# A change to a kernel

A Trainium2 kernel in raw Bass. Each change is traced through the code before it is run; then its result is given, and at the end why.

## The inputs

From the reference program:

~~~python
kernel_name = 'mk_recurrent_d1_jaxref_r4_e6d03b'
_drawn_inputs = setup_inputs
def setup_inputs(seed: int=0):
    np.random.seed(seed)
    _w = jnp.asarray
    def _L0_attn_setup():
        import jax, jax.numpy as jnp
        import numpy as np
        B, S, D = (8, 512, 256)
        key = jax.random.key(seed)
        k1, k2, k3, k4 = jax.random.split(key, 4)
        x = jax.random.normal(k1, (B, S, D), dtype=jnp.float32)
        W0 = jax.random.normal(k2, (D, D), dtype=jnp.float32) / jnp.sqrt(jnp.float32(D))
        Wkv = jax.random.normal(k3, (2 * D, D), dtype=jnp.float32) / jnp.sqrt(jnp.float32(D))
        bkv = jax.random.normal(k4, (2 * D,), dtype=jnp.float32) * 0.01
        eta = jnp.float32(0.1)
        return {'x': x, 'W0': W0, 'Wkv': Wkv, 'bkv': bkv, 'eta': eta}
    _L0_attn_in = _L0_attn_setup()
    def _L0_ffn_setup():
        import jax, jax.numpy as jnp
        import numpy as np
        HIDDEN = 256
        NUM_EXPERTS = 16
        TOP_K = 6
        EPS = 1e-10
        key = jax.random.key(seed)
        k1, k2, k3, k4 = jax.random.split(key, 4)
        tokens = jax.random.normal(k1, (4, 512, HIDDEN), dtype=jnp.float32)
        bound = 1.0 / np.sqrt(HIDDEN)
        router_w = jax.random.uniform(k2, (NUM_EXPERTS, HIDDEN), jnp.float32, -bound, bound)
        router_b = jax.random.uniform(k3, (NUM_EXPERTS,), jnp.float32, -bound, bound)
        expert_w = jax.random.normal(k4, (NUM_EXPERTS, HIDDEN, HIDDEN), dtype=jnp.float32) / np.sqrt(HIDDEN)
        return {'tokens': tokens, 'router_w': router_w, 'router_b': router_b, 'expert_w': expert_w}
    _L0_ffn_in = _L0_ffn_setup()
    _d = {'L0_attn_x': _L0_attn_in['x'], 'L0_attn_W0': _L0_attn_in['W0'], 'L0_attn_Wkv': _L0_attn_in['Wkv'], 'L0_attn_bkv': _L0_attn_in['bkv'], 'L0_attn_eta': _L0_attn_in['eta'], 'L0_ffn_router_w': _L0_ffn_in['router_w'], 'L0_ffn_router_b': _L0_ffn_in['router_b'], 'L0_ffn_expert_w': _L0_ffn_in['expert_w']}
    _x0 = _d['L0_attn_x']
    _d['L0_attn_x'] = jax.random.normal(jax.random.fold_in(jax.random.key(seed), 1), (8, 1024, 256), dtype=_x0.dtype)
    del _x0
    return _d
def setup_inputs(seed=0):
    import zlib
    import numpy as np
    out = dict(_drawn_inputs(seed))
    spreads = {}
    factors = {'L0_attn_bkv': 200.0}
    for name, (base, spread) in spreads.items():
        noise = np.random.default_rng([zlib.crc32(name.encode()), seed]).standard_normal(out[name].shape)
        drawn = base * np.exp(spread * noise) if base else spread * noise
        out[name] = jnp.asarray(drawn.astype(out[name].dtype))
    for name, factor in factors.items():
        out[name] = (out[name] * factor).astype(out[name].dtype)
    return out
~~~

## The kernel

This version passes the check below. Parts that the changes do not touch are left out, as marked.

~~~python
import concourse.bass as bass
from concourse import mybir
from contextlib import ExitStack
FP32 = mybir.dt.float32
FP16 = mybir.dt.float16
FP32R = mybir.dt.float32r
INT32 = mybir.dt.int32
ALU = mybir.AluOpType
ACT = mybir.ActivationFunctionType
AX = mybir.AxisListType
ALL_ADD = bass.bass_isa.ReduceOp.add
P = 128
BATCH, STEPS, D = 8, 1024, 256
CHUNK_STEPS = P // BATCH
CHUNKS = STEPS // CHUNK_STEPS
HALVES = D // P
EXPERTS, TOP_K = 16, 6
GROUPS = EXPERTS // 2
EXPERT_BANKS = 4
LN_EPS, EPS = 1e-5, 1e-10
# ... lines 21 to 27 stand in the diff
ACT_GROUPS = (1, 5)
DVE_GROUPS = tuple(g for g in range(GROUPS) if g not in ACT_GROUPS)
ZS = 2 * len(DVE_GROUPS)
PS = 2 * len(ACT_GROUPS)
MAGIC = 0x5F3759DF
EXPONENT = 0x7F800000
def program(nc, x_in, w0t_in, wvr_in, expert_in, b_in, rb_in, eta_in, out):
    ctx = ExitStack()
    with ctx:
# ... lines 37 to 40 left out
        def sem(name):
            return ctx.enter_context(nc.semaphore(name))
        x_all = sb("x_all", [P, CHUNKS, D])
        w_raw = sb("w_raw", [P, HALVES, EXPERTS, D])
        w_hi = sb("w_hi", [P, HALVES, EXPERTS, D], FP16)
        w_lo = sb("w_lo", [P, HALVES, EXPERTS, D], FP16)
        vr_raw = sb("vr_raw", [P, HALVES, VR])
        vr_hi = sb("vr_hi", [P, HALVES, VR], FP16)
        vr_lo = sb("vr_lo", [P, HALVES, VR], FP16)
        state = sb("state", [P, HALVES, D])
# ... lines 51 to 54 left out
        ident = sb("ident", [P, P])
# ... lines 56 to 58 left out
        squares_p = sb("squares_p", [P, 2 + W_LOTS])
        squares_all = sb("squares_all", [P, 2 + W_LOTS])
# ... lines 61 to 66 left out
        scale = sb("scale", [P, 2 + W_LOTS])
        unscale = sb("unscale", [P, 2 + W_LOTS])
        un_e = sb("un_e", [P, EXPERTS])
        q = sb("q", [P, 1])
        half_unq = sb("half_unq", [P, 1])
# ... lines 72 to 92 left out
        s3 = sb("s3", [P, P])
        s2 = sb("s2", [P, P])
        s1 = sb("s1", [P, P])
        s0 = sb("s0", [P, P])
# ... lines 97 to 102 left out
        state_hi = sb("state_hi", [P, HALVES, D], FP32R)
# ... lines 104 to 116 left out
        sel = sb("sel", [P, 2, EXPERTS])
# ... lines 118 to 123 left out
        factor = sb("factor", [P, 2, 1])
        gate = sb("gate", [P, 2, EXPERTS])
# ... lines 126 to 143 left out
        vr_loaded = sem("vr_loaded")
        w_loaded = [sem(f"w_loaded{n}") for n in range(W_LOTS)]
        stored = sem("stored")
        const_ready = sem("const_ready")
        mask_scaled = sem("mask_scaled")
        squares_ready = sem("squares_ready")
        all_ready = sem("all_ready")
        scale_ready = sem("scale_ready")
        hi_ready = sem("hi_ready")
        lo_ready = sem("lo_ready")
        setup_step = sem("setup_step")
        setup_pool = sem("setup_pool")
        state_ready = sem("state_ready")
        state_high = sem("state_high")
# ... lines 158 to 166 left out
        transposed = sem("transposed")
        xh_ready = sem("xh_ready")
        xt_ready = sem("xt_ready")
        xl_ready = sem("xl_ready")
        vr_done = sem("vr_done")
        v_ready = sem("v_ready")
        route = sem("route")
        ex_ready = sem("ex_ready")
        gram_done = sem("gram_done")
        n1_ready = sem("n1_ready")
        p2_done = sem("p2_done")
        n2_ready = sem("n2_ready")
        p4_done = sem("p4_done")
        n4_ready = sem("n4_ready")
        p8_done = sem("p8_done")
        s3_ready = sem("s3_ready")
        s2_done = sem("s2_done")
        s2_ready = sem("s2_ready")
        s1_done = sem("s1_done")
        s1_ready = sem("s1_ready")
        s0_done = sem("s0_done")
        s0_ready = sem("s0_ready")
# ... lines 189 to 205 left out
        def past(k, n):
            return not isinstance(k, int) or k >= n
        def in_loop(eng, body):
            for k in range(FIRST):
                body(k, k % 2)
            with eng.Fori(0, (CHUNKS - FIRST - LAST) // 2) as pair:
                for r in range(2):
                    body(2 * pair + (FIRST + r), r)
            for k in range(CHUNKS - LAST, CHUNKS):
# ... lines 215 to 224 stand in the diff
            with sp.Fori(0, CHUNKS) as k:
                sp.wait_ge(out_ready, k + 1)
                sp.dma_start(out[:, k, :], x_all[:, k, :]).then_inc(stored, 16)
            sp.wait_ge(stored, 16 * CHUNKS)
        @block.gpsimd
        def _(pool):
            nc.gpsimd.memset(ident[:], 0.0).then_inc(setup_pool, 1)
# ... lines 232 to 234 left out
            nc.gpsimd.affine_select(out=ident[:], in_=ident[:], compare_op=ALU.not_equal, fill=1.0, base=0,
                                    pattern=[[-1, P]], channel_multiplier=1).then_inc(const_ready, 1)
            low3 = lower[:].rearrange("p (j r) -> p j r", r=BATCH)
            upp3 = upper[:].rearrange("p (j r) -> p j r", r=BATCH)
            nc.gpsimd.affine_select(out=low3, in_=low3, compare_op=ALU.is_ge, fill=0.0, base=-BATCH,
                                    pattern=[[-BATCH, CHUNK_STEPS], [0, BATCH]],
                                    channel_multiplier=1).then_inc(const_ready, 1)
            nc.gpsimd.affine_select(out=upp3, in_=upp3, compare_op=ALU.is_ge, fill=0.0, base=-1,
                                    pattern=[[BATCH, CHUNK_STEPS], [0, BATCH]],
                                    channel_multiplier=-1).then_inc(const_ready, 1)
            nc.gpsimd.memset(ones[:], 1.0).then_inc(const_ready, 1)
            nc.gpsimd.memset(neg_half[:], -0.5).then_inc(const_ready, 1)
            nc.gpsimd.memset(three_halves[:], 1.5).then_inc(const_ready, 1)
# ... lines 248 to 261 stand in the diff
                    nc.gpsimd.tensor_tensor(b, a, nvh[:, r, :], ALU.mult).then_inc(newton, 1)
                    pool.wait_ge(newton, base + (4 * n + 3))
                    nc.gpsimd.tensor_tensor(c, b, three_halves[:], ALU.add).then_inc(newton, 1)
                    pool.wait_ge(newton, base + (4 * n + 4))
                    if n == 2 and past(k, 2):
                        pool.wait_ge(xn_ready, k - 1)
                    nc.gpsimd.tensor_tensor(rs[n + 1][:, r, :], guess, c, ALU.mult).then_inc(newton, 1)
                    if n < 2:
# ... lines 270 to 282 stand in the diff
                pool.wait_ge(part_sum, 3 * (k + 1))
                pool.wait_ge(z_sum, 2 * k + 1)
                if past(k, 2):
                    pool.wait_ge(th_ready, k - 1)
                nc.gpsimd.tensor_tensor(z[:, r, :], zeo[:], parts[:], ALU.add).then_inc(z_sum, 1)
            def silu_of(k, r):
                pool.wait_ge(th_ready, k + 1)
                nc.gpsimd.tensor_tensor(zt[:], z[:, r, :], th[:, r, :], ALU.mult).then_inc(zt_ready, 1)
                pool.wait_ge(zt_ready, k + 1)
                if past(k, 2):
                    pool.wait_ge(sg_ready, k - 1)
                nc.gpsimd.tensor_tensor(silu2[:, r, :], z[:, r, :], zt[:], ALU.add).then_inc(silu_ready, 1)
            def low_rows(k, r):
                pool.wait_ge(rows_high, k + 1)
                nc.gpsimd.tensor_tensor(xn_lo[:], xn[:, r, :], xn_hi[:].bitcast(FP32),
                                        ALU.subtract).then_inc(rows_low, 1)
            def result(k, r):
                pool.wait_ge(sg_ready, k + 1)
                nc.gpsimd.tensor_tensor(x_all[:, k, :], sg[:, r, :], x_all[:, k, :],
# ... lines 302 to 307 stand in the diff
                pool.wait_ge(err_ready, k + 1)
                pool.wait_ge(v_ready, k + 1)
                if past(k, 2):
                    pool.wait_ge(sg_ready, k - 1)
                nc.gpsimd.tensor_tensor(y[:, r, :], err[:, r, :], v[:, r, :], ALU.add).then_inc(y_ready, 1)
                pool.wait_ge(part_step, PS * k + 2)
                if past(k, 1):
                    pool.wait_ge(part_sum, 3 * k)
                nc.gpsimd.tensor_tensor(psum01[:], part[:, r, 0, :], part[:, r, 1, :],
                                        ALU.add).then_inc(part_sum, 1)
                if past(k, 1):
                    result(k - 1, 1 - r)
                if exists(k + 3):
                    newton_steps(k + 3, 1 - r)
                pool.wait_ge(part_step, PS * k + 4)
                nc.gpsimd.tensor_tensor(psum23[:], part[:, r, 2, :], part[:, r, 3, :],
                                        ALU.add).then_inc(part_sum, 1)
                pool.wait_ge(part_sum, 3 * k + 2)
                if past(k, 1):
                    pool.wait_ge(z_sum, 2 * k)
                nc.gpsimd.tensor_tensor(parts[:], psum01[:], psum23[:], ALU.add).then_inc(part_sum, 1)
            in_loop(pool, body)
        @block.scalar
        def _(act):
            act.dma_start(vr_raw[:], wvr_in).then_inc(vr_loaded, 16)
            act.dma_start(state[:], w0t_in).then_inc(small_loaded, 16)
# ... lines 334 to 342 stand in the diff
                    act.wait_ge(group_done[EXPERT_BANKS - 1], 2 * (k - 1))
                nc.scalar.activation(xt_hi[:, r, :, :], t_bank[:, :, 0:P], ACT.Copy,
                                     scale=X_SCALE).then_inc(xh_ready, 1)
            def transposed_out(k):
                if past(k, 1):
                    act.wait_ge(gram_done, k)
                nc.scalar.activation(xt[:], t_bank[:, :, 0:P], ACT.Copy).then_inc(xt_ready, 1)
            def tx_out(k, r):
                act.wait_ge(tx_done, k + 1)
                if past(k, 1):
                    act.wait_ge(err_ready, k)
                nc.scalar.activation(tx_hi[:], mem_bank[:, 0:D].rearrange("p (h t) -> p h t", h=HALVES), ACT.Copy)
                nc.scalar.activation(neg_t1[:], mem_bank[:, D:D + 1], ACT.Copy, scale=-1.0).then_inc(tx_ready, 1)
            def high_rows(k, r):
                if past(k, 1):
# ... lines 358 to 364 left out
            def high_state(k):
                act.wait_ge(state_ready, k + 1)
                nc.scalar.activation(state_hi[:], state[:], ACT.Copy).then_inc(state_high, 1)
            def group(k, r, n):
                g = ACT_GROUPS[n]
                bank = g % EXPERT_BANKS
                act.wait_ge(group_done[bank], 2 * k + (g // EXPERT_BANKS + 1))
                if n == 0:
                    act.wait_ge(route, ROUTE * (k + 1))
                    if past(k, 2):
                        act.wait_ge(part_sum, 3 * (k - 1))
                for j in range(2):
                    e = 2 * g + j
                    nc.scalar.activation(part[:, r, 2 * n + j, :], e_bank[bank][:, j * D:(j + 1) * D], ACT.Copy,
                                         scale=gate[:, r, e:e + 1]).then_inc(part_step, 1)
            def squares(k):
                act.wait_ge(p2_done, k + 1)
                nc.scalar.activation(n2[:, 0:P - 16], inv_bank[:, 0, 0:P - 16], ACT.Copy)
                nc.scalar.activation(n2t[:, 16:P], inv_bank[:, 1, 16:P], ACT.Copy).then_inc(n2_ready, 1)
            def fourths(k):
                act.wait_ge(p4_done, k + 1)
                nc.scalar.activation(n4[:, 0:P - 32], inv_bank[:, 0, 0:P - 32], ACT.Copy)
                nc.scalar.activation(n4t[:, 64:P], inv_bank[:, 1, 64:P], ACT.Copy).then_inc(n4_ready, 1)
            def exponent(k, r):
                act.wait_ge(route, ROUTE * k + 3)
                nc.scalar.activation(ex[:, r, 0:EXPERTS], logit[:, r, :], ACT.Exp, bias=neg_max[:, r, :],
                                     accum_out=ex_sum[:, r, :]).then_inc(ex_ready, 1)
            def tanh_of(k, r):
                act.wait_ge(z_sum, 2 * (k + 1))
                if past(k, 2):
                    act.wait_ge(silu_ready, k - 1)
                nc.scalar.activation(th[:, r, :], z[:, r, :], ACT.Tanh, scale=0.5).then_inc(th_ready, 1)
            def lot_squares(n):
                act.wait_ge(w_loaded[n], 16)
                lot = slice(n * LOT, (n + 1) * LOT)
                nc.scalar.activation(w_lo[:, :, lot, :].rearrange("p h e d -> p h (e d)"),
# ... lines 401 to 407 stand in the diff
                                     scale=scale[:, 2 + n:3 + n]).then_inc(hi_ready, 1)
            act.wait_ge(vr_loaded, 16)
            nc.scalar.activation(vr_lo[:, :, 0:D], vr_raw[:, :, 0:D], ACT.Square,
# ... lines 411 to 430 stand in the diff
                tx_out(k, r)
                if exists(k + 1):
# ... lines 433 to 443 stand in the diff
                if exists(k + 1):
                    squares(k + 1)
                    exponent(k + 1, 1 - r)
                high_state(k)
                if exists(k + 1):
                    fourths(k + 1)
                group(k, r, 1)
            in_loop(act, body)
            last = CHUNKS - 1
            tanh_of(last, last % 2)
        @block.vector
        def _(dve):
            def stats_waits(k):
                dve.wait_ge(x_loaded, 16 if isinstance(k, int) and k < HEAD else 16 * (k - (HEAD - 2)))
            def stats_first(k, r):
                nc.vector.bn_stats(stats[:, r, :], x_all[:, k, :]).then_inc(stat_step, 1)
            def stats_second_waits(k):
                if past(k, 2):
# ... lines 462 to 465 left out
            def guess_of(k, r):
                base = STAT * k
                dve.wait_ge(stat_step, base + 2)
                nc.vector.tensor_scalar(vare[:, r, :], mv[:, r, 1:2], LN_EPS, None, ALU.add).then_inc(stat_step, 1)
# ... lines 470 to 473 left out
                nc.vector.tensor_scalar(rs[0][:, r, :].bitcast(INT32), half_bits[:, r, :], -1.0, float(MAGIC),
                                        ALU.mult, ALU.add).then_inc(stat_step, 1)
            def stats_of(k, r):
                stats_waits(k)
                stats_first(k, r)
                stats_second_waits(k)
                stats_second(k, r)
                guess_of(k, r)
            def normalize(k, r):
                dve.wait_ge(newton, NEWTON * (k + 1))
                if past(k, 2):
                    dve.wait_ge(grad_done, k - 1)
                nc.vector.tensor_scalar(xn[:, r, :], x_all[:, k, :], mv[:, r, 0:1], rs[3][:, r, :],
                                        ALU.subtract, ALU.mult).then_inc(xn_ready, 1)
            steps = [0]
            def link(ins):
                steps[0] += 1
# ... lines 491 to 497 stand in the diff
                                             ALU.logical_shift_right))
                link(nc.vector.tensor_scalar(shifted[:, c], halved[:, c], float(129 << 22), None, ALU.add))
                link(nc.vector.tensor_scalar(power[:, c].bitcast(INT32), shifted[:, c], EXPONENT, None,
                                             ALU.bitwise_and))
                link(nc.vector.reciprocal(rpower[:, c], power[:, c]))
                link(nc.vector.tensor_scalar(unscale[:, c], power[:, c], 1.0 / (W_TOP * X_SCALE), None, ALU.mult))
                nc.vector.tensor_scalar(scale[:, c], rpower[:, c], W_TOP, None, ALU.mult).then_inc(scale_ready, 1)
            def lot_low(n):
                lot = slice(n * LOT, (n + 1) * LOT)
                dve.wait_ge(hi_ready, 3 + n)
                nc.vector.scalar_tensor_tensor(
                    out=w_lo[:, :, lot, :].rearrange("p h e d -> p h (e d)"),
                    in0=w_raw[:, :, lot, :].rearrange("p h e d -> p h (e d)"), scalar=scale[:, 2 + n:3 + n],
                    in1=w_hi[:, :, lot, :].rearrange("p h e d -> p h (e d)"), op0=ALU.mult,
                    op1=ALU.subtract).then_inc(lo_ready, 1)
            def low_parts(k, r):
                dve.wait_ge(xh_ready, k + 1)
                if past(k, 1):
                    dve.wait_ge(group_done[EXPERT_BANKS - 1], 2 * (k - 1)) if past(k, 2) else None
                dve.wait_ge(xt_ready, k + 1)
                nc.vector.scalar_tensor_tensor(out=xt_lo[:, r, :, :], in0=t_bank[:, :, 0:P], scalar=X_SCALE,
                                               in1=xt_hi[:, r, :, :], op0=ALU.mult,
                                               op1=ALU.subtract).then_inc(xl_ready, 1)
            def gram_out(k):
                dve.wait_ge(gram_done, k + 1)
                nc.vector.tensor_tensor(n1[:], inv_bank[:, 0, :], lower[:], ALU.mult)
                nc.vector.tensor_tensor(n1t[:], inv_bank[:, 0, :], upper[:], ALU.mult).then_inc(n1_ready, 1)
# ... lines 525 to 539 left out
            def top_gates(k, r):
                base = ROUTE * k
                nc.vector.max(top_e[:, r, :], ex[:, r, 0:EXPERTS]).then_inc(route, 1)
                dve.wait_ge(route, base + 4)
                nc.vector.memset(top_e[:, r, TOP_K:8], -1.0).then_inc(route, 1)
                dve.wait_ge(route, base + 5)
                nc.vector.tensor_scalar(ex_eps[:, r, :], ex_sum[:, r, :], EPS, None, ALU.mult).then_inc(route, 1)
                nc.vector.match_replace(rest[:, r, :], top_e[:, r, :], ex[:, r, :], 0.0).then_inc(route, 1)
                dve.wait_ge(route, base + 7)
                nc.vector.scalar_tensor_tensor(out=sel[:, r, :], in0=ex[:, r, 0:EXPERTS], scalar=1.0,
                                               in1=rest[:, r, 0:EXPERTS], op0=ALU.mult, op1=ALU.subtract,
                                               accum_out=sel_sum[:, r, :]).then_inc(route, 1)
            def gates_norm(k, r):
                base = ROUTE * k
                dve.wait_ge(route, base + 8)
                nc.vector.tensor_tensor(denom[:, r, :], ex_eps[:, r, :], sel_sum[:, r, :], ALU.add).then_inc(route, 1)
                dve.wait_ge(route, base + 9)
                nc.vector.reciprocal(rdenom[:, r, :], denom[:, r, :]).then_inc(route, 1)
                dve.wait_ge(route, base + 10)
                nc.vector.tensor_scalar(acc[:, r, :], sel_sum[:, r, :], rdenom[:, r, :], EPS, ALU.mult,
                                        ALU.max).then_inc(route, 1)
                nc.vector.tensor_scalar(eps_term[:, r, :], sel_sum[:, r, :], rdenom[:, r, :], EPS, ALU.mult,
                                        ALU.mult).then_inc(route, 1)
            def gates_scaled(k, r):
                base = ROUTE * k
                dve.wait_ge(route, base + 11)
                nc.vector.reciprocal(racc[:, r, :], acc[:, r, :]).then_inc(route, 1)
                dve.wait_ge(route, base + 13)
                nc.vector.tensor_tensor(factor[:, r, :], rdenom[:, r, :], racc[:, r, :], ALU.mult).then_inc(route, 1)
                dve.wait_ge(route, base + 14)
                if past(k, 2):
                    dve.wait_ge(part_step, PS * (k - 1))
                nc.vector.scalar_tensor_tensor(out=gate[:, r, :], in0=sel[:, r, :], scalar=factor[:, r, :],
                                               in1=un_e[:], op0=ALU.mult, op1=ALU.mult).then_inc(route, 1)
            def identity_plus_eighth(k):
                dve.wait_ge(p8_done, k + 1)
                nc.vector.tensor_tensor(s3[:, 64:P], inv_bank[:, 0, 64:P], ident[:, 64:P], ALU.add).then_inc(s3_ready, 1)
            def add_product(k, done, dst, src, first, op, ready):
                dve.wait_ge(done, k + 1)
                nc.vector.tensor_tensor(dst[:, first:P], src[:, first:P], inv_bank[:, 0, first:P], op).then_inc(ready, 1)
            def low_tx(k):
                dve.wait_ge(tx_ready, k + 1)
                nc.vector.tensor_tensor(tx_lo[:], mem_bank[:, 0:D].rearrange("p (h t) -> p h t", h=HALVES),
                                        tx_hi[:].bitcast(FP32), ALU.subtract).then_inc(tx_low, 1)
            def low_err(k, r):
                dve.wait_ge(err_high, k + 1)
                nc.vector.tensor_tensor(err_lo[:], err[:, r, :], err_hi[:].bitcast(FP32),
                                        ALU.subtract).then_inc(err_low, 1)
            def low_state(k):
                dve.wait_ge(state_high, k + 1)
                nc.vector.tensor_tensor(state_lo[:], state[:], state_hi[:].bitcast(FP32),
                                        ALU.subtract).then_inc(state_low, 1)
            def err_out(k, r):
                dve.wait_ge(err_done, k + 1)
                dve.wait_ge(tx_ready, k + 1)
                if past(k, 2):
                    dve.wait_ge(y_ready, k - 1)
                nc.vector.scalar_tensor_tensor(out=err[:, r, :], in0=b_row[:], scalar=neg_t1[:], in1=mem_bank[:, 0:D],
                                               op0=ALU.mult, op1=ALU.add).then_inc(err_ready, 1)
            def update(k):
                dve.wait_ge(grad_done, k + 1)
                flat = state[:].rearrange("p h e -> p (h e)")
                nc.vector.scalar_tensor_tensor(out=flat, in0=mem_bank[:], scalar=neg_c[:], in1=flat,
                                               op0=ALU.mult, op1=ALU.add).then_inc(state_ready, 1)
            def group(k, r, n):
                g = DVE_GROUPS[n]
                bank = g % EXPERT_BANKS
                base = ZS * k
                dve.wait_ge(group_done[bank], 2 * k + (g // EXPERT_BANKS + 1))
                if n == 0:
                    dve.wait_ge(route, ROUTE * (k + 1))
                    if past(k, 2):
                        dve.wait_ge(z_sum, 2 * (k - 1))
                for j in range(2):
                    e = 2 * g + j
                    src = e_bank[bank][:, j * D:(j + 1) * D]
                    if n == 0:
                        nc.vector.tensor_scalar(zacc[:, r, j, :], src, gate[:, r, e:e + 1],
                                                None if j else eps_term[:, r, :], ALU.mult,
                                                ALU.bypass if j else ALU.add).then_inc(z_step, 1)
                    else:
                        dve.wait_ge(z_step, base + (2 * n + j - 1))
                        nc.vector.scalar_tensor_tensor(out=zacc[:, r, j, :], in0=src, scalar=gate[:, r, e:e + 1],
                                                       in1=zacc[:, r, j, :], op0=ALU.mult,
                                                       op1=ALU.add).then_inc(z_step, 1)
            def gated(k, r):
                dve.wait_ge(silu_ready, k + 1)
                dve.wait_ge(y_ready, k + 1)
                if past(k, 2):
                    dve.wait_ge(out_ready, k - 1)
                nc.vector.scalar_tensor_tensor(out=sg[:, r, :], in0=silu2[:, r, :], scalar=half_unq[:],
# ... lines 631 to 684 stand in the diff
                if nxt:
                    logits_out(k + 1, 1 - r)
                low_err(k, r)
                if nxt:
                    top_logit_waits(k + 1)
                    gram_out(k + 1)
                    top_logit(k + 1, 1 - r)
                if nnn:
# ... lines 693 to 699 stand in the diff
                    guess_of(k + 3, 1 - r)
                group(k, r, 1)
# ... lines 702 to 708 stand in the diff
                group(k, r, 2)
                if nn:
                    normalize(k + 2, r)
                if nxt:
# ... lines 713 to 719 stand in the diff
                    add_product(k + 1, s1_done, s1, s2, 16, ALU.add, s1_ready)
                    gates_norm(k + 1, 1 - r)
                group(k, r, 4)
                if nxt:
                    add_product(k + 1, s0_done, s0, s1, 8, ALU.subtract, s0_ready)
                    gates_scaled(k + 1, 1 - r)
                group(k, r, 5)
# ... lines 727 to 730 left out
            nc.vector.tensor_tensor(zeo[:], zacc[:, r, 0, :], zacc[:, r, 1, :], ALU.add).then_inc(z_sum, 1)
            dve.wait_ge(part_sum, 3 * (k + 1))
            dve.wait_ge(z_sum, 2 * k + 1)
            nc.vector.tensor_tensor(z[:, r, :], zeo[:], parts[:], ALU.add).then_inc(z_sum, 1)
            dve.wait_ge(th_ready, k + 1)
            dve.wait_ge(z_sum, 2 * k + 2)
            nc.vector.scalar_tensor_tensor(out=silu2[:, r, :], in0=th[:, r, :], scalar=1.0, in1=z[:, r, :],
                                           op0=ALU.add, op1=ALU.mult).then_inc(silu_ready, 1)
# ... lines 739 to 741 left out
            nc.vector.tensor_tensor(x_all[:, k, :], sg[:, r, :], x_all[:, k, :], ALU.add).then_inc(out_ready, 1)
        @block.tensor
        def _(pe):
            def transposes(k, r):
# ... lines 746 to 748 left out
                for h in range(HALVES):
                    last = nc.tensor.transpose(t_bank[:, h, 0:P], xn[:, r, h * P:(h + 1) * P], ident[:])
                last.then_inc(transposed, 1)
            def split_product(dst, r, hi, lo):
# ... lines 753 to 755 left out
                for h in range(HALVES):
                    last = nc.tensor.matmul(dst, xt_lo[:, r, h, :], hi(h), start=False, stop=(h == HALVES - 1))
# ... lines 758 to 764 left out
            def gram(k):
                pe.wait_ge(xt_ready, k + 1)
                for h in range(HALVES):
                    last = nc.tensor.matmul(inv_bank[:, 0, :], xt[:, h, :], xt[:, h, :], start=(h == 0),
                                            stop=(h == HALVES - 1))
                last.then_inc(gram_done, 1)
            def squares(k):
                pe.wait_ge(n1_ready, k + 1)
                nc.tensor.matmul(inv_bank[:, 0, 0:P - 16], n1t[:], n1[:, 0:P - 16], start=True, stop=True)
                nc.tensor.matmul(inv_bank[:, 1, 16:P], n1[:], n1t[:, 16:P], start=True, stop=True).then_inc(p2_done, 1)
            def fourths(k):
                pe.wait_ge(n2_ready, k + 1)
                nc.tensor.matmul(inv_bank[:, 0, 0:P - 32], n2t[:], n2[:, 0:P - 32], start=True, stop=True)
                nc.tensor.matmul(inv_bank[:, 1, 64:P], n2[:], n2t[:, 64:P], start=True, stop=True).then_inc(p4_done, 1)
# ... lines 779 to 793 left out
            def errors(k):
# ... lines 795 to 799 left out
                for h in range(HALVES):
                    nc.tensor.matmul(dst, tx_hi[:, h, :], state_hi[:, h, :], start=(h == 0), stop=False)
                    nc.tensor.matmul(dst, tx_hi[:, h, :], state_lo[:, h, :], start=False, stop=False)
                    last = nc.tensor.matmul(dst, tx_lo[:, h, :], state_hi[:, h, :], start=False,
                                            stop=(h == HALVES - 1))
                last.then_inc(err_done, 1)
            def gradient(k):
# ... lines 807 to 810 left out
                for h in range(HALVES):
                    dst, rows = mem_bank[:, h * D:(h + 1) * D], slice(h * P, (h + 1) * P)
                    nc.tensor.matmul(dst, xn_hi[:, rows], err_hi[:], start=True, stop=False)
                    nc.tensor.matmul(dst, xn_hi[:, rows], err_lo[:], start=False, stop=False)
                    last = nc.tensor.matmul(dst, xn_lo[:, rows], err_hi[:], start=False, stop=True)
                last.then_inc(grad_done, 1)
            def experts(k, r, g):
                bank = g % EXPERT_BANKS
                if isinstance(k, int) and k == 0 and g < EXPERT_BANKS:
# ... lines 820 to 824 left out
                    n = DVE_GROUPS.index((g - EXPERT_BANKS) % GROUPS)
                    pe.wait_ge(z_step, ZS * (k if g >= EXPERT_BANKS else k - 1) + 2 * (n + 1))
                if isinstance(k, int) and k == 0:
                    pe.wait_ge(hi_ready, 3 + 2 * g // LOT)
# ... lines 829 to 841 stand in the diff
            product(0, s2_ready, n2, s2, 16, s1_done)
            product(0, s1_ready, n1, s1, 8, s0_done)
            def body(k, r):
# ... lines 845 to 850 left out
                if more:
                    values_and_logits(k + 1, 1 - r)
                    gram(k + 1)
                experts(k, r, 1)
                gradient(k)
                if more:
                    squares(k + 1)
                experts(k, r, 2)
                if more:
                    fourths(k + 1)
# ... lines 861 to 864 left out
                if more:
                    product(k + 1, s3_ready, n4, s3, 32, s2_done)
# ... lines 867 to 902 left out
~~~

## The check

Each version is built for the chip and then run in the instruction-level simulator with its race detector on. The run must end, and the outputs must be finite and agree with the reference within bounds. A version can fail by a data race, a semaphore race, a deadlock, NaN or inf, wrong values, a read of memory that it has not written, or a refusal by the build. The simulator fills memory that was never written with NaN and refuses most reads of bytes that still belong to an earlier tile.

## Change 1, to the kernel above

~~~diff
--- before.py
+++ after.py
@@ -21,7 +21,8 @@
 VR = D + EXPERTS
 X_SCALE = 256.0
 W_TOP = 16384.0
-W_LOTS = 4
+W_LOTS = 8
+FIRST_LOTS = 2
 LOT = EXPERTS // W_LOTS
 HEAD = 3
 FIRST, LAST = 2, 4
@@ -215,10 +216,16 @@
                 body(k, k % 2)
         def exists(k):
             return not isinstance(k, int) or k < CHUNKS
+        def load_lot(eng, n):
+            lot = slice(n * LOT, (n + 1) * LOT)
+            eng.dma_start(w_raw[:, :, lot, :], expert_in[:, :, lot, :]).then_inc(w_loaded[n], 16)
         block = ctx.enter_context(nc.Block())
         @block.sync
         def _(sp):
             sp.dma_start(x_all[:, 0:HEAD, :], x_in[:, 0:HEAD, :]).then_inc(x_loaded, 16)
+            sp.wait_ge(vr_loaded, 16)
+            for n in range(FIRST_LOTS, W_LOTS):
+                load_lot(sp, n)
             with sp.Fori(HEAD, CHUNKS) as k:
                 sp.wait_ge(x_loaded, 16 * (k - (HEAD - 1)))
                 sp.dma_start(x_all[:, k, :], x_in[:, k, :]).then_inc(x_loaded, 16)
@@ -248,14 +255,17 @@
             nc.gpsimd.memset(ex[:], -1.0).then_inc(const_ready, 1)
             for t in (n2, n2t, n4, n4t):
                 nc.gpsimd.memset(t[:], 0.0).then_inc(const_ready, 1)
-            pool.wait_ge(const_ready, 1)
-            for t in (s3, s2, s1, s0):
-                nc.gpsimd.tensor_copy(t[:], ident[:]).then_inc(const_ready, 1)
+            def all_squares(first, last):
+                pool.wait_ge(squares_ready, last)
+                nc.gpsimd.partition_all_reduce(squares_all[:, first:last], squares_p[:, first:last], P,
+                                               ALL_ADD).then_inc(all_ready, 1)
             def newton_steps(k, r):
                 pool.wait_ge(stat_step, STAT * (k + 1))
                 base = NEWTON * k
                 nc.gpsimd.tensor_tensor(nvh[:, r, :], vare[:, r, :], neg_half[:], ALU.mult).then_inc(newton, 1)
                 for n in range(3):
+                    if isinstance(k, int) and k == 0 and n == 2:
+                        all_squares(0, 2)
                     guess, a, b, c = rs[n][:, r, :], nt_a[:, r, n:n + 1], nt_b[:, r, n:n + 1], nt_c[:, r, n:n + 1]
                     nc.gpsimd.tensor_tensor(a, guess, guess, ALU.mult).then_inc(newton, 1)
                     pool.wait_ge(newton, base + (4 * n + 2))
@@ -270,13 +280,14 @@
                         pool.wait_ge(newton, base + (4 * n + 5))
             pool.wait_ge(const_ready, 7)
             newton_steps(0, 0)
+            pool.wait_ge(const_ready, 1)
+            for t in (s3, s2, s1, s0):
+                nc.gpsimd.tensor_copy(t[:], ident[:]).then_inc(const_ready, 1)
+            all_squares(2, 4)
             newton_steps(1, 1)
-            for n in range(2 + W_LOTS):
-                pool.wait_ge(squares_ready, n + 1)
-                nc.gpsimd.partition_all_reduce(squares_all[:, n:n + 1], squares_p[:, n:n + 1], P,
-                                               ALL_ADD).then_inc(all_ready, 1)
-                if n == 2:
-                    newton_steps(2, 0)
+            all_squares(4, 6)
+            newton_steps(2, 0)
+            all_squares(6, 8)
             def z_total(k, r):
                 pool.wait_ge(z_step, ZS * (k + 1))
                 nc.gpsimd.tensor_tensor(zeo[:], zacc[:, r, 0, :], zacc[:, r, 1, :], ALU.add).then_inc(z_sum, 1)
@@ -302,6 +313,8 @@
                                         ALU.add).then_inc(out_ready, 1)
             def body(k, r):
                 low_rows(k, r)
+                if not past(k, 1):
+                    all_squares(8, 10)
                 if past(k, 1):
                     z_total(k - 1, 1 - r)
                     silu_of(k - 1, 1 - r)
@@ -334,9 +347,8 @@
             act.dma_start(b_row[:], b_in.broadcast_to([P, D])).then_inc(small_loaded, 16)
             act.dma_start(rb_row[:], rb_in.broadcast_to([P, EXPERTS])).then_inc(small_loaded, 16)
             act.dma_start(eta[:], eta_in.broadcast_to([P, 1])).then_inc(small_loaded, 16)
-            for n in range(W_LOTS):
-                act.dma_start(w_raw[:, :, n * LOT:(n + 1) * LOT, :],
-                              expert_in[:, :, n * LOT:(n + 1) * LOT, :]).then_inc(w_loaded[n], 16)
+            for n in range(FIRST_LOTS):
+                load_lot(act, n)
             def high_parts(k, r):
                 act.wait_ge(transposed, k + 1)
                 if past(k, 2):
@@ -401,7 +413,7 @@
                                      w_raw[:, :, lot, :].rearrange("p h e d -> p h (e d)"), ACT.Square,
                                      accum_out=squares_p[:, 2 + n:3 + n]).then_inc(squares_ready, 1)
             def lot_high(n):
-                act.wait_ge(scale_ready, 2)
+                act.wait_ge(scale_ready, 2 + n // 2)
                 lot = slice(n * LOT, (n + 1) * LOT)
                 nc.scalar.activation(w_hi[:, :, lot, :].rearrange("p h e d -> p h (e d)"),
                                      w_raw[:, :, lot, :].rearrange("p h e d -> p h (e d)"), ACT.Copy,
@@ -411,20 +423,24 @@
                                  accum_out=squares_p[:, 0:1]).then_inc(squares_ready, 1)
             nc.scalar.activation(vr_lo[:, :, D:VR], vr_raw[:, :, D:VR], ACT.Square,
                                  accum_out=squares_p[:, 1:2]).then_inc(squares_ready, 1)
-            lot_squares(0)
             act.wait_ge(scale_ready, 1)
             nc.scalar.activation(vr_hi[:, :, 0:D], vr_raw[:, :, 0:D], ACT.Copy, scale=scale[:, 0:1]).then_inc(hi_ready, 1)
             nc.scalar.activation(vr_hi[:, :, D:VR], vr_raw[:, :, D:VR], ACT.Copy,
                                  scale=scale[:, 1:2]).then_inc(hi_ready, 1)
-            act.wait_ge(const_ready, 15)
             high_parts(0, 0)
             transposed_out(0)
-            for n in range(1, W_LOTS):
-                lot_squares(n)
+            lot_squares(0)
+            lot_squares(1)
+            act.wait_ge(const_ready, 11)
             squares(0)
+            lot_squares(2)
+            fourths(0)
             exponent(0, 0)
-            fourths(0)
             lot_high(0)
+            lot_squares(3)
+            lot_high(1)
+            lot_squares(4)
+            lot_squares(5)
             def body(k, r):
                 if exists(k + 1):
                     high_parts(k + 1, 1 - r)
@@ -433,11 +449,16 @@
                     transposed_out(k + 1)
                 high_rows(k, r)
                 if not past(k, 1):
-                    lot_high(1)
+                    lot_high(2)
+                    lot_squares(6)
                 high_err(k, r)
                 if not past(k, 1):
-                    lot_high(2)
+                    lot_squares(7)
                     lot_high(3)
+                    lot_high(4)
+                    lot_high(5)
+                    lot_high(6)
+                    lot_high(7)
                 if past(k, 1):
                     tanh_of(k - 1, 1 - r)
                 group(k, r, 0)
@@ -491,7 +512,7 @@
                 ins.then_inc(setup_step, 1)
                 dve.wait_ge(setup_step, steps[0])
             def scales_of(first, last):
-                dve.wait_ge(all_ready, last)
+                dve.wait_ge(all_ready, last // 2)
                 c = slice(first, last)
                 link(nc.vector.tensor_scalar(clamped[:, c], squares_all[:, c], 2.0 ** -40, None, ALU.max))
                 link(nc.vector.tensor_scalar(halved[:, c], clamped[:, c].bitcast(INT32), 1, None,
@@ -631,54 +652,58 @@
                                                in1=y[:, r, :], op0=ALU.mult, op1=ALU.mult).then_inc(sg_ready, 1)
             for k in range(2):
                 stats_of(k, k)
-            for k in range(2):
-                normalize(k, k)
-            stats_of(2, 0)
             dve.wait_ge(small_loaded, 64)
             link(nc.vector.tensor_scalar(neg_c[:], eta[:], -2.0 / (BATCH * D), None, ALU.mult))
             dve.wait_ge(const_ready, 3)
             link(nc.vector.tensor_scalar(c_pos[:], neg_c[:], -1.0, None, ALU.mult))
+            scales_of(0, 2)
+            normalize(0, 0)
+            link(nc.vector.tensor_scalar(q[:], scale[:, 0:1], X_SCALE, None, ALU.mult))
+            nc.vector.tensor_scalar(half_unq[:], unscale[:, 0:1], 0.5, None, ALU.mult)
             nc.vector.tensor_scalar(lower[:], lower[:], c_pos[:], None, ALU.mult).then_inc(mask_scaled, 1)
             nc.vector.tensor_scalar(upper[:], upper[:], c_pos[:], None, ALU.mult).then_inc(mask_scaled, 1)
-            dve.wait_ge(vr_loaded, 16)
-            link(nc.vector.tensor_tensor(state[:], state[:], vr_raw[:, :, 0:D], ALU.subtract))
-            scales_of(0, 2)
             for n, c in ((0, slice(0, D)), (1, slice(D, VR))):
                 dve.wait_ge(hi_ready, n + 1)
                 nc.vector.scalar_tensor_tensor(out=vr_lo[:, :, c], in0=vr_raw[:, :, c], scalar=scale[:, n:n + 1],
                                                in1=vr_hi[:, :, c], op0=ALU.mult, op1=ALU.subtract).then_inc(lo_ready, 1)
-            link(nc.vector.tensor_scalar(q[:], scale[:, 0:1], X_SCALE, None, ALU.mult))
-            nc.vector.tensor_scalar(half_unq[:], unscale[:, 0:1], 0.5, None, ALU.mult)
+            low_parts(0, 0)
             nc.vector.tensor_scalar(b_row[:], b_row[:], q[:], None, ALU.mult).then_inc(setup_step, 1)
             steps[0] += 1
-            link(nc.vector.tensor_scalar(state[:], state[:], q[:], None, ALU.mult))
-            nc.vector.tensor_copy(state_hi[:], state[:]).then_inc(state_high, 1)
-            low_state(0)
+            b_scaled = steps[0]
             dve.wait_ge(mask_scaled, 2)
-            dve.wait_ge(const_ready, 15)
-            low_parts(0, 0)
+            gram_out(0)
+            link(nc.vector.tensor_tensor(state[:], state[:], vr_raw[:, :, 0:D], ALU.subtract))
+            dve.wait_ge(setup_step, b_scaled)
             logits_out(0, 0)
             top_logit_waits(0)
-            gram_out(0)
+            link(nc.vector.tensor_scalar(state[:], state[:], q[:], None, ALU.mult))
             top_logit(0, 0)
-            scales_of(2, 2 + W_LOTS)
-            link(nc.vector.tensor_copy(un_e[:].rearrange("p (n e) -> p n e", e=LOT),
-                                       unscale[:, 2:2 + W_LOTS].unsqueeze(2).broadcast_to([P, W_LOTS, LOT])))
+            nc.vector.tensor_copy(state_hi[:], state[:]).then_inc(state_high, 1)
+            scales_of(2, 4)
+            low_state(0)
             dve.wait_ge(ex_ready, 1)
+            dve.wait_ge(const_ready, 15)
+            identity_plus_eighth(0)
             top_gates(0, 0)
-            identity_plus_eighth(0)
+            normalize(1, 1)
+            add_product(0, s2_done, s2, s3, 32, ALU.add, s2_ready)
+            lot_low(0)
+            add_product(0, s1_done, s1, s2, 16, ALU.add, s1_ready)
             gates_norm(0, 0)
-            add_product(0, s2_done, s2, s3, 32, ALU.add, s2_ready)
-            gates_scaled(0, 0)
-            add_product(0, s1_done, s1, s2, 16, ALU.add, s1_ready)
-            lot_low(0)
+            stats_of(2, 0)
+            scales_of(4, 6)
             add_product(0, s0_done, s0, s1, 8, ALU.subtract, s0_ready)
+            lot_low(1)
+            scales_of(6, 8)
             def body(k, r):
                 nxt, nn, nnn = exists(k + 1), exists(k + 2), exists(k + 3)
                 low_tx(k)
                 if nxt:
                     low_parts(k + 1, 1 - r)
-                group(k, r, 0)
+                if past(k, 1):
+                    group(k, r, 0)
+                else:
+                    lot_low(2)
                 err_out(k, r)
                 if nnn:
                     stats_waits(k + 3)
@@ -693,7 +718,12 @@
                     stats_first(k + 3, 1 - r)
                     stats_second_waits(k + 3)
                 if not past(k, 1):
-                    lot_low(1)
+                    lot_low(3)
+                    scales_of(8, 10)
+                    link(nc.vector.tensor_copy(un_e[:].rearrange("p (n e) -> p n e", e=LOT),
+                                               unscale[:, 2:2 + W_LOTS].unsqueeze(2).broadcast_to([P, W_LOTS, LOT])))
+                    gates_scaled(k, r)
+                    group(k, r, 0)
                 update(k)
                 if nnn:
                     stats_second(k + 3, 1 - r)
@@ -702,7 +732,7 @@
                 if past(k, 1):
                     gated(k - 1, 1 - r)
                 else:
-                    lot_low(2)
+                    lot_low(4)
                 low_state(k + 1)
                 if nxt:
                     identity_plus_eighth(k + 1)
@@ -713,7 +743,9 @@
                     add_product(k + 1, s2_done, s2, s3, 32, ALU.add, s2_ready)
                     dve.wait_ge(ex_ready, k + 2)
                 if not past(k, 1):
-                    lot_low(3)
+                    lot_low(5)
+                    lot_low(6)
+                    lot_low(7)
                 group(k, r, 3)
                 if nxt:
                     top_gates(k + 1, 1 - r)
@@ -829,13 +861,13 @@
                     pe.wait_ge(lo_ready, 3 + 2 * g // LOT)
                 split_product(e_bank[bank][:], r, lambda h: w_hi[:, h, 2 * g:2 * g + 2, :],
                               lambda h: w_lo[:, h, 2 * g:2 * g + 2, :]).then_inc(group_done[bank], 1)
-            pe.wait_ge(const_ready, 15)
+            pe.wait_ge(const_ready, 1)
             transposes(0, 0)
+            gram(0)
+            squares(0)
             pe.wait_ge(hi_ready, 2)
             pe.wait_ge(lo_ready, 2)
             values_and_logits(0, 0)
-            gram(0)
-            squares(0)
             fourths(0)
             eighth(0)
             product(0, s3_ready, n4, s3, 32, s2_done)
~~~

### Trace

1. The hunks in order.
- Constants: `W_LOTS` 4 to 8, so `LOT` = 2; `FIRST_LOTS` = 2. `squares_p`, `scale` and `unscale` become 10 columns wide.
- `load_lot`: lots 0 and 1 load from the scalar queue, lots 2 to 7 from sync after `vr_loaded`.
- Pool: the `s3..s0` copies move behind `newton_steps(0, 0)`; `all_squares` reduces column pairs, the last pair in body 0.
- Scalar: `lot_high` waits `scale_ready` 2 + n // 2; the setup is reordered, and lots 2 to 7 are scaled in body 0.
- Vector: `scales_of` waits `all_ready` `last // 2`; the setup is reordered; `un_e`, `gates_scaled(0)` and the first `group(0, 0, 0)` move into body 0.
- Tensor: the first wait is `const_ready` 1; `gram(0)` and `squares(0)` go ahead of `values_and_logits(0, 0)`.

2. Loads. Each `w_loaded[n]` still receives one 16, with a semaphore per lot, and `lot_squares(n)` waits for its own. The sync queue waits `vr_loaded` 16, which the scalar queue's first DMA supplies. Every lot is waited for under its own name.

3. `const_ready` counts. The ident, lower and upper selects make 3, `ones`, `neg_half` and `three_halves` 6, `ex` 7, the four zeroed tiles 11, and the four copies 15. Scalar waits 11 before writing `n2`, `n4` and `ex`. Vector waits 15 before `identity_plus_eighth(0)`, and tensor's 1 covers `ident`. The moved waits cover what follows them.

4. Reductions. `squares_ready` is 1 and 2 for the vr parts and 3 + n for lot n. The pairs wait 2, 4, 6, 8 and 10, so `all_ready` runs 1 to 5. `scales_of(0,2)` waits 1 and `scales_of(8,10)` waits 5. `lot_high(7)` waits `scale_ready` 2 + 3 = 5, and `lot_high(0)` waits 2. Each scale column is written before its reader.

5. Does the setup jam? `normalize(0, 0)` needs Pool's Newton steps for chunk 0, which contain `all_squares(0, 2)`; that needs only the two vr squares, the first compute in scalar's setup. `scales_of(2, 4)` needs `squares_ready` 4, lots 0 and 1, placed after `transposed_out(0)`, which follows `normalize(0, 0)`. `normalize(1, 1)` needs Newton 1, after `all_squares(2, 4)`. `scales_of(4, 6)` needs lot 3's squares, ahead of `lot_high(1)`; `lot_high(0)` before them needs `scale_ready` 2, already issued. `scales_of(6, 8)` needs lots 4 and 5. No cycle appears in the setup.

6. Was a load wait lost with `dve.wait_ge(vr_loaded, 16)`? The first vector read of `vr_raw` now follows `scales_of(0, 2)`; its chain runs through `all_ready`, `squares_ready` and scalar's wait on `vr_loaded`, so the data has landed. `b_row` is scaled and then waited for with `b_scaled` before `logits_out`.

7. Experts. With `LOT` = 2, `3 + 2 * g // LOT` is 3 + g, and group g uses lot g. `hi_ready` and `lo_ready` reach 3 + n in lot order, so the tensor waits match. Lot 2 in body 0: `lot_low(2)` waits `hi_ready` 5, from `lot_high(2)` behind `high_rows(0)`, whose `scale_ready` 3 came in the setup.

8. The route counter for one chunk. `top_gates` increments with the max and then waits base + 4, so three increments come before it, as `exponent`'s wait `ROUTE * k + 3` also says. Next come memset 5, `ex_eps` 6, `match_replace` 7, `sel` 8, `denom` 9, `rdenom` 10, `acc` 11, `eps_term` 12, `racc` 13, `factor` 14, `gate` 15. The waits base + 7, 9, 10, 13 and 14 fit this count. So `ROUTE` is 15, and the first three belong to `logits_out` and `top_logit`.

9. Does the move of `gates_scaled(0)` keep that order? The setup now ends with `gates_norm(0, 0)`, leaving `route` at 12. In body 0, the vector queue runs `logits_out(k + 1, 1 - r)`, `low_err`, `top_logit_waits(k + 1)`, `gram_out(k + 1)` and `top_logit(k + 1, 1 - r)`, all for chunk 1 with base 15. Only further down, after `lot_low(3)` and `scales_of(8, 10)`, does it reach `gates_scaled(k, r)`, which carries increments 13, 14 and 15 of chunk 0. Before the change these three were made in the setup, and in later trips `gates_scaled(k + 1)` still comes in body k, ahead of `logits_out(k + 2)`.

10. What chunk 1's logit steps wait for. The bodies of `logits_out`, `top_logit_waits` and `top_logit` are left out. Their three increments are a chain: logits, their maximum, its negative. The Trainium skill's Vector page says that DRAIN does not make a same-engine read-after-write safe, so a dependent step needs a semaphore wait, and the counter for these steps is `route` with base 15. The smallest such wait would be 16. Even if all three of chunk 1's increments were issued, `route` could stand at no more than 12 + 3 = 15 at that point. The missing three are on the same in-order vector queue, behind the wait. Vector would then stop in body 0 for ever, with scalar and tensor following.

11. And if the unseen waits used another counter? Then `route` would be 15 before `gates_scaled(0)` begins. Its waits for base + 13 and base + 14 would be met without `racc` and `factor`, and `group` on scalar, waiting `ROUTE * (k + 1)` = 15, could read `gate` before it is written. That branch is a race on `racc`, `factor` and `gate`. Both branches break; the printed lines alone establish the overtaking.

12. Remaining places. `all_squares(8, 10)` in Pool's body 0 follows `low_rows(0)`; it waits `squares_ready` 10, from `lot_squares(7)` behind `high_err(0)`, which needs `err_out(0)`, issued before the stuck point. It closes. The new two-column scale slices are plain vector operands.

13. Weighing. Setup, loads, reductions and lots hold up. The fault is the relocation of `gates_scaled(0)` behind chunk 1's logit steps while both share the cumulative `route`. The likeliest first symptom is a vector wait of 16 or more that only later vector instructions could satisfy, on every schedule. A data race is the second possibility, if the unseen waits are not on `route`. The forecast is a hang.

Verdict before the run: it deadlocks (chance of passing: 4 in 100).

### Result

The version failed with a data race.

~~~text
RaceCondition: Single-core race (core 0)
READ(scale) without proper synchronization with prior op WRITE(scale) which is DVE instruction #19, but this READ is only synchronized with DVE instructions through #18.
Prior Instruction I-1067 : DVE TensorScalarPtr wait:S[setup_step]>=8 out=[dt.float32@scale_set:[[10, 128], [1, 2]]] in=[dt.float32@rpower_set:[[10, 128], [1, 2]], 16384] op0=AluOpType.mult reverse0=False op1=AluOpType.bypass reverse1=False apply_transpose=False is_tensor_scalar_addr=False is_scalar_tensor_tensor=False is_tensor_tensor_scan=False negate_second_output=False  update:S[scale_ready]++1
Current Instruction I-1070 : DVE TensorScalarPtr out=[dt.float32@q_set:[[1, 128], [1, 1]]] in=[dt.float32@scale_set:[[10, 128], [1, 1]], 256] op0=AluOpType.mult reverse0=False op1=AluOpType.bypass reverse1=False apply_transpose=False is_tensor_scalar_addr=False is_scalar_tensor_tensor=False is_tensor_tensor_scan=False negate_second_output=False  update:S[setup_step]++1
~~~

## Trying a fix

The message sets the write of `scale[:, 0:2]`, I-1067 (DVE instruction #19), against I-1070, which reads `scale[:, 0:1]` into `q`, synchronized only through #18. `scales_of(0, 2)` ends with that write: it raises `scale_ready` and is not a `link`. Before the change, the `hi_ready` waits stood before `q` and reached the write through scalar's `scale_ready` wait. The hoisted `q` line lost them; queue order is no substitute. A wait for `scale_ready` 1 right there supplies the order. The other printed `scale` readers still have waits.

A second fault is steps 9 and 10's: `gates_scaled(0)` sits behind chunk 1's route steps, likely a deadlock. `scales_of(8, 10)`, `un_e` and it belong after `err_out(0)`, which releases `high_err(0)` and thus `lot_squares(7)`, before `logits_out(1)`.

~~~diff
--- before.py
+++ after.py
@@ -659,4 +659,5 @@
             scales_of(0, 2)
             normalize(0, 0)
+            dve.wait_ge(scale_ready, 1)
             link(nc.vector.tensor_scalar(q[:], scale[:, 0:1], X_SCALE, None, ALU.mult))
             nc.vector.tensor_scalar(half_unq[:], unscale[:, 0:1], 0.5, None, ALU.mult)
@@ -706,4 +707,9 @@
                     lot_low(2)
                 err_out(k, r)
+                if not past(k, 1):
+                    scales_of(8, 10)
+                    link(nc.vector.tensor_copy(un_e[:].rearrange("p (n e) -> p n e", e=LOT),
+                                               unscale[:, 2:2 + W_LOTS].unsqueeze(2).broadcast_to([P, W_LOTS, LOT])))
+                    gates_scaled(k, r)
                 if nnn:
                     stats_waits(k + 3)
@@ -720,8 +726,4 @@
                 if not past(k, 1):
                     lot_low(3)
-                    scales_of(8, 10)
-                    link(nc.vector.tensor_copy(un_e[:].rearrange("p (n e) -> p n e", e=LOT),
-                                               unscale[:, 2:2 + W_LOTS].unsqueeze(2).broadcast_to([P, W_LOTS, LOT])))
-                    gates_scaled(k, r)
                     group(k, r, 0)
                 update(k)
~~~

The wait makes `q` follow the `scale` write, and `route` reaches 15 before chunk 1's first increment, so every cumulative wait keeps its meaning. The moved `scales_of(8, 10)` needs `all_ready` 5, hence `lot_squares(7)`; scalar reaches that through `err_ready` 1, raised just before, and Pool only needs `low_rows(0)`. No printed cycle remains. The risk is a left-out wait or another race among the reordered setup lines; a pass is likelier than not. Chance of passing: 77 in 100.

The patched version passed the check.

The passing run confirms the wait before `q`: it cures the race, whose order was missing. It does not show that the `route` reorder was needed: no run had the wait without the reorder, and the reorder rests on left-out logit lines and `high_err`'s body. Vector now waits for `lot_squares(7)` before chunk 1's logits; `racc` and `factor`, which do not read `un_e`, could have stayed in the setup. The patched version was not run on a chip.

## Why change 1 failed

The rule comes from the message and the Trainium skill's Vector page: a same-engine read after write on the vector engine, with no explicit drain between, needs a semaphore, and queue order does not supply one. Before the change, `dve.wait_ge(hi_ready, n + 1)` protected the `q` line; `normalize(0, 0)`, with its `newton` wait, does not.

On a chip harm is unlikely: the page measured that one intervening DVE op removes the stale read, and `normalize` stands between. That is a measurement, not a guarantee, and no chip run shows this pair.

The trace in hindsight. Step 4 went wrong: "Each scale column is written before its reader." It followed `scale_ready` to scalar but never looked at vector's own readers, and took issue order for completion. Step 6 followed the `scales_of(0, 2)` chain for `vr_raw` yet passed over the `q` line. Comparing which `scales_of` line lacks `link`, and which wait stood before the removed `q` line, would have shown the race.

Step 10 cited the very rule that decides the case but applied it only to `route`. Step 13's "Setup, loads, reductions and lots hold up" is therefore false, and the hang it forecasts is not what the run reported; the data race it names as the second possibility is one on other tiles. Step 1 also misstates one move: `group(0, 0, 0)` was already in body 0 and only moved further down in it. Step 9's "The setup now ends with `gates_norm(0, 0)`" holds only of the `route` steps, and `low_err` in its list belongs to chunk 0, not chunk 1.

The hang of steps 9 and 10 is not shown by any run: the first stopped at the race, and the patched version has `gates_scaled(0)` ahead of chunk 1's logit steps. The arithmetic, 12 + 3 = 15 against a smallest wait of 16, holds if the unprinted logit waits are on `route`, so it is likely a second fault.

To carry over. When an engine's instructions are reordered, list for each read that moved or lost a wait the semaphore that its producer increments, and check that the reading engine still waits on it, directly or through something ordered after it, even where the producer is on the same engine. A final write outside the linked chain is not covered by that chain's own `setup_step` waits.
